# A change to a kernel

A Trainium2 kernel in Tile for eight cores. Each change is traced through the code before it is run; then its result is given, and at the end why.

## The inputs

From the reference program:

~~~python
kernel_name = 'mk_prb_d2_jaxref_r8_03e24e'
~~~

The reference program's inputs, by name, type and shape, before any split over the cores:

~~~text
L0_attn_x: bfloat16 [8, 256, 128]
L0_attn_Wq: bfloat16 [128, 128]
L0_attn_bq: bfloat16 [128]
L0_attn_Wk: bfloat16 [128, 128]
L0_attn_bk: bfloat16 [128]
L0_attn_Wv: bfloat16 [128, 128]
L0_attn_bv: bfloat16 [128]
L0_attn_Wo: bfloat16 [128, 128]
L0_attn_bo: bfloat16 [128]
L0_ffn_gate_w: bfloat16 [8, 128]
L0_ffn_experts_gate_up: bfloat16 [8, 352, 128]
L0_ffn_experts_down: bfloat16 [8, 128, 176]
L0_ffn_shared_gate_w: bfloat16 [352, 128]
L0_ffn_shared_up_w: bfloat16 [352, 128]
L0_ffn_shared_down_w: bfloat16 [128, 352]
L0_ffn_shared_expert_gate_w: bfloat16 [1, 128]
L1_attn_Wq: bfloat16 [128, 1024]
L1_attn_bq: bfloat16 [1024]
L1_attn_Wkv: bfloat16 [128, 256]
L1_attn_bkv: bfloat16 [256]
L1_attn_Wo: bfloat16 [1024, 128]
L1_ffn_wg_red: bfloat16 [16, 128]
L1_ffn_wg: bfloat16 [8, 16]
L1_ffn_w1: bfloat16 [8, 128, 512]
L1_ffn_b1: bfloat16 [8, 512]
L1_ffn_w2: bfloat16 [8, 512, 128]
L1_ffn_b2: bfloat16 [8, 128]
~~~

## The kernel

This version passes the check below.

~~~python
import math
from contextlib import ExitStack
import numpy as np
import concourse.bass as bass
from concourse import mybir
import ml_dtypes
AF = mybir.ActivationFunctionType
ALU = mybir.AluOpType
BF = mybir.dt.bfloat16
HF = mybir.dt.float16
F32 = mybir.dt.float32
I32 = mybir.dt.int32
AX = mybir.AxisListType
EN = mybir.EngineType
NEG = -1.0e30
CAP = 64
NDYN = 3
NS = (8 + NDYN) * CAP
def input_shard_spec():
    return {"L0_attn_x": (("core_a", "core_b", "hbm"), None, None)}
class _Table:
    def __init__(self):
        self.parts, self.at, self.n = [], {}, 0
    def add(self, name, a, kind="f16"):
        a = np.asarray(a, np.float32)
        full = np.zeros((128, a.shape[1]), np.float32)
        full[: a.shape[0]] = a
        if kind == "f16":
            bits = full.astype(np.float16).view(np.uint16)
        elif kind == "bf16":
            bits = full.astype(ml_dtypes.bfloat16).view(np.uint16)
        else:
            bits = full.view(np.uint16)
        self.at[name] = (self.n, bits.shape[1], kind)
        self.parts.append(bits)
        self.n += bits.shape[1]
        if self.n % 2:
            self.parts.append(np.zeros((128, 1), np.uint16))
            self.n += 1
    def array(self):
        return np.ascontiguousarray(np.concatenate(self.parts, 1)).view(np.float16)
    def views(self, tile):
        dts = {"f16": HF, "bf16": BF, "f32": F32}
        out = {}
        for k, (o, n, kind) in self.at.items():
            ap = tile[:, o:o + n]
            out[k] = ap if kind == "f16" else ap.bitcast(dts[kind])
        return out
def _tables():
    p = np.arange(128)
    ta = _Table()
    eye = np.eye(128, dtype=np.float32)
    ta.add("ident", eye)
    ta.add("nident", -eye)
    h = np.arange(16)
    i, j = h % 4, h // 4
    ta.add("hm", (p[:, None] // 8 == h), "f32")
    ta.add("aug", (p[:, None] == 32 * j + 8 * ((i + 1) % 4)), "f32")
    tb = _Table()
    q, k = p[:, None], p[None, :]
    tb.add("mask_qk", np.where(k <= q, 0.0, NEG), "bf16")
    tb.add("mask_kq", np.where(q <= k, 0.0, NEG), "bf16")
    tb.add("ones", np.ones((128, 128)))
    tb.add("triu", (q < k))
    pos = np.arange(256, dtype=np.float32)[:, None]
    inv = np.exp(-math.log(10000.0) * np.arange(0, 128, 2, dtype=np.float32) / 128).astype(np.float32)
    ang = pos * inv[None, :]
    pe = np.zeros((256, 128), np.float32)
    pe[:, 0::2] = np.sin(ang)
    pe[:, 1::2] = np.cos(ang)
    tb.add("peT", np.ascontiguousarray(pe.T))
    e = np.arange(8)
    tb.add("lte", (e[:, None] < e[None, :]))
    tb.add("lti", (e[:, None] <= e[None, :]))
    tb.add("lt64", 64.0 * (e[:, None] < e[None, :]))
    tb.add("eidx", e[:, None])
    tb.add("iota64", np.broadcast_to(64.0 * np.arange(1, 4), (128, 3)))
    tb.add("offs", np.concatenate([0.0 * e, 64.0 * e, 512.0 - 64.0 - 64.0 * e])[None, :])
    tb.add("rev", np.broadcast_to(8.0 - e, (128, 8)))
    tb.add("iotab", np.broadcast_to(np.array([0, 1, 2, 99]), (128, 4)))
    tb.add("slot", p[:, None] + 128.0 * np.arange(6)[None, :], "f32")
    tb.add("iota", np.broadcast_to(np.arange(NS), (128, NS)))
    return ta, tb
def kernel(tc, ins, outs):
    nc = tc.nc
    out = outs[0]
    V, S_, G, T = nc.vector, nc.scalar, nc.gpsimd, nc.tensor
    ta, tb = _tables()
    ta_d = nc.inline_tensor(ta.array(), name="ta")
    tb_d = nc.inline_tensor(tb.array(), name="tb")
    with (
        nc.allow_non_contiguous_dma(reason="small weights"),
        nc.allow_low_precision(reason="16-bit operands"),
        tc.sbuf_pool(name="w", bufs=1) as wp,
        tc.sbuf_pool(name="work", bufs=2) as kp,
        tc.psum_pool(name="ps_s", bufs=2) as ps_s,
        tc.psum_pool(name="ps_st", bufs=2) as ps_st,
        tc.psum_pool(name="ps_o", bufs=1) as ps_o,
        tc.psum_pool(name="ps_m", bufs=3) as ps_m,
        ExitStack() as stack,
    ):
        stack.enter_context(tc.manual_schedule(engines={EN.PE, EN.Activation, EN.DVE, EN.SP, EN.Pool}))
        cnt = [0]
        def sb(shape, dt=BF, name=None, pool=wp, **kw):
            cnt[0] += 1
            return pool.tile(list(shape), dt, name=name or f"t{cnt[0]}", **kw)
        def pm(shape, dt=F32, pool=ps_m, tag="m"):
            cnt[0] += 1
            return pool.tile(list(shape), dt, name=f"pm{cnt[0]}", tag=tag)
        def mm(o, l, r, start=False):
            T.matmul(o, l, r, start=start, stop=True, skip_group_check=True)
        def col(ap):
            return ap.rearrange("(o c) -> o c", o=1)
        x_in = sb([128, 2, 128], name="x_in")
        tat = sb([128, ta.n], HF, name="tat")
        w0 = sb([128, 4, 128], name="w0")
        rg = sb([9, 128], name="rg")
        rb = sb([2, 128], name="rb")
        rc_ = sb([11, 128], name="rc_")
        bo = sb([128, 128], name="bo")
        guT = sb([128, 2816], name="guT")
        suT = sb([128, 2, 352], name="suT")
        dS = sb([128, 3, 128], name="dS")
        nc.sync.dma_start(out=x_in[:], in_=ins["L0_attn_x"][0].rearrange("(p t) c -> p t c", t=2))
        nc.scalar.dma_start(out=tat[:], in_=ta_d[:])
        nc.sync.dma_start(out=w0[:, 1, :], in_=ins["L0_attn_Wk"][:, :])
        nc.scalar.dma_start(out=w0[:, 0, :], in_=ins["L0_attn_Wq"][:, :])
        nc.gpsimd.dma_start(out=rb[0:1, :], in_=col(ins["L0_attn_bq"]))
        nc.gpsimd.dma_start(out=rb[1:2, :], in_=col(ins["L0_attn_bk"]))
        nc.gpsimd.dma_start(out=rg[8:9, :], in_=ins["L0_ffn_shared_expert_gate_w"][:, :])
        G.memset(bo[:].bitcast(F32), 0.0)
        nc.gpsimd.dma_start(out=bo[0:1, :], in_=col(ins["L0_attn_bo"]))
        nc.sync.dma_start(out=rg[0:8, :], in_=ins["L0_ffn_gate_w"][:, :])
        S_.preload_act_table_set("silu_and_others")
        nc.sync.dma_start_transpose(out=guT[:], in_=ins["L0_ffn_experts_gate_up"].rearrange("e i h -> (e i) h"))
        nc.sync.dma_start(out=w0[:, 2, :], in_=ins["L0_attn_Wv"][:, :])
        for w, nm in enumerate(("shared_gate_w", "shared_up_w")):
            nc.sync.dma_start_transpose(out=suT[:, w, :], in_=ins["L0_ffn_" + nm][:, :])
        nc.sync.dma_start(out=w0[:, 3, :], in_=ins["L0_attn_Wo"][:, :])
        nc.sync.dma_start(out=rc_[0:2, :], in_=ins["L1_attn_bkv"].rearrange("(h d) -> h d", d=128))
        nc.sync.dma_start(out=rc_[2:3, :], in_=col(ins["L0_attn_bv"]))
        nc.sync.dma_start(out=rc_[3:11, :], in_=ins["L1_attn_bq"].rearrange("(h d) -> h d", d=128))
        dnr = ins["L0_ffn_experts_down"].rearrange("e h i -> (e h) i")
        dA = sb([128, 8, 128], name="dA")
        dB = sb([128, 7, 128], name="dB")
        dC = sb([128, 8, 128], name="dC")
        nc.sync.dma_start_transpose(out=dA[:].rearrange("p e h -> p (e h)"), in_=dnr[:, 0:128])
        A = ta.views(tat)
        ident, nident = A["ident"], A["nident"]
        eps = sb([128, 1], F32, name="eps")
        V.memset(eps[:], 1e-5)
        junk = sb([128, 256], HF, name="junk")
        V.memset(junk[:].bitcast(F32), 0.0)
        mhalf = sb([128, 2], F32, name="mhalf")
        V.memset(mhalf[:], -0.5)
        onesb = sb([128, 128], HF, name="onesb")
        V.memset(onesb[:], 1.0)
        mx = sb([128, 4, 2, 128], HF, name="mx")
        V.memset(mx[:].bitcast(F32), 0.0)
        v0 = sb([128, 2, 16, 9], HF, name="v0")
        V.memset(v0[:, :, :, 8:9], 1.0)
        obank = ps_o.tile([128, 512], F32, name="obank", tag="o")
        fill = [True]
        def warm(n, bank=None):
            for _ in range(n):
                if bank is None:
                    mm(obank[:, 384:512], junk[:, 0:128], junk[:, 128:256], start=fill[0])
                    fill[0] = False
                else:
                    mm(bank[:], junk[:, 0:128], junk[:, 128:256], start=True)
        warm(32)
        def stats(src, tag):
            st = sb([128, 2, 6], F32, name=f"st{tag}")
            mv = sb([128, 2, 2], F32, name=f"mv{tag}")
            for t in range(2):
                V.bn_stats(st[:, t, :], src[:, t, :])
            for t in range(2):
                V.bn_aggr(mv[:, t, :], st[:, t, :])
            return mv
        def normalise(src, mv, rs, tag, dst):
            xn = sb([128, 2, 128], HF, name=f"xn{tag}")
            for t in range(2):
                V.tensor_scalar(xn[:, t, :], src[:, t, :], mv[:, t, 0:1], rs[:, t:t + 1], ALU.subtract, ALU.mult)
            pt = pm([128, 2, 128], HF)
            for t in range(2):
                T.transpose(pt[:, t, :], xn[:, t, :], ident)
            V.tensor_copy(dst, pt[:])
            return xn
        mv0 = stats(x_in, "0")
        rs0 = sb([128, 2], F32, name="rs0")
        ve0 = sb([128, 2], F32, name="ve0")
        V.tensor_scalar(ve0[:], mv0[:, :, 1], 1e-5, None, ALU.add)
        G.tensor_tensor(rs0[:], ve0[:], mhalf[:], ALU.pow)
        xnT = sb([128, 256], HF, name="xnT")
        xn = normalise(x_in, mv0, rs0, "0", xnT[:].rearrange("c (t p) -> c t p", t=2))
        pgw = pm([128, 9])
        mm(pgw[:], rg[:], ident[0:9, 0:9], start=True)
        gwT = sb([128, 9], name="gwT")
        S_.copy(gwT[:], pgw[:])
        pb0 = pm([128, 2])
        mm(pb0[:], rb[:], ident[0:2, 0:2], start=True)
        b0 = sb([128, 2], F32, name="b0")
        S_.copy(b0[:], pb0[:])
        warm(4)
        hh = sb([128, 4, 12, CAP], HF, name="hh")
        pq = pm([128, 256])
        mm(pq[:], w0[:, 0, :], xnT[:], start=True)
        pk = pm([128, 256])
        mm(pk[:], w0[:, 1, :], xnT[:], start=True)
        qT0 = sb([128, 256], HF, name="qT0")
        kT0 = sb([128, 256], HF, name="kT0")
        kx = sb([128, 16, 256], HF, name="kx")
        V.tensor_scalar(qT0[:], pq[:], b0[:, 0:1], None, ALU.add)
        S_.activation(kT0[:], pk[:], AF.Identity, bias=b0[:, 1:2])
        pl = pm([128, 2, 9])
        for t in range(2):
            mm(pl[:, t, :], xnT[:, t * 128:(t + 1) * 128], gwT[:], start=(t == 0))
        warm(18)
        lg = sb([128, 2, 9], F32, name="lg")
        S_.copy(lg[:], pl[:])
        def mask_k(eng, i, j):
            h = 4 * j + i
            eng.tensor_scalar(kx[:, h, :], kT0[:], A["hm"][:, h:h + 1], A["aug"][:, h:h + 1], ALU.mult, ALU.add)
        heads = [(i, j) for i in range(4) for j in range(4)]
        for n in range(2):
            mask_k(V, *heads[n])
        for n in range(2, 16):
            mask_k(G, *heads[n])
        sc0 = 1.0 / math.sqrt(8.0)
        po = obank[:, 0:288].rearrange("p (t h d) -> p t h d", t=2, h=16)
        on = sb([128, 2, 16, 8], HF, name="on")
        qm = sb([128, 4, 256], HF, name="qm")
        def l0_s(i, j):
            pss = ps_s.tile([128, 2, 256], F32, name=f"s{i}{j}", tag="s")
            for qt in range(2):
                mm(pss[:, qt, :], qT0[:, qt * 128:(qt + 1) * 128], kx[:, 4 * j + i, :], start=(qt == 0))
            return pss
        def l0_m(i, j, pss):
            V.reduce_max(mx[:, i, :, 32 * j + 8 * ((i + 1) % 4)], pss[:], axis=AX.X)
        def l0_neg(i, on_act):
            pn = pm([128, 256])
            if on_act:
                mm(pn[:], ident, qT0[:], start=True)
            for qt in range(2):
                mm(pn[:, qt * 128:(qt + 1) * 128], mx[:, i, qt, :], nident, start=(not on_act and qt == 0))
            if on_act:
                S_.copy(qm[:, i, :], pn[:])
            else:
                V.tensor_tensor(qm[:, i, :], qT0[:], pn[:], ALU.add)
        pTs = {}
        po2 = []
        def l0_exp(i, j):
            pst = ps_st.tile([128, 2, 256], F32, name=f"st{i}{j}", tag="st")
            for kt in range(2):
                mm(pst[:, kt, :], kx[:, 4 * j + i, kt * 128:(kt + 1) * 128], qm[:, i, :], start=(kt == 0))
            pT = sb([128, 2, 256], name=f"pT{i}{j}", pool=kp, tag="pT", bufs=3)
            S_.activation(pT[:], pst[:], AF.Exp, scale=sc0)
            pTs[i, j] = pT
        def l0_pv(i, j):
            h = 4 * j + i
            if (i, j) == (3, 0):
                po2.append(pm([128, 2, 4, 9]))
            pT = pTs.pop((i, j))
            for qt in range(2):
                for kt in range(2):
                    o = po[:, qt, h, :] if i < 3 else po2[0][:, qt, j, :]
                    mm(o, pT[:, kt, qt * 128:(qt + 1) * 128], v0[:, kt, h, :],
                       start=(i in (0, 3) and j == 0 and qt == 0 and kt == 0))
        def l0_norm(lo, hi):
            n = hi - lo
            rec = sb([128, 2, 4, n], F32, name=f"rec{lo}")
            po5 = po.rearrange("p t (j i) d -> p t j i d", i=4)
            on5 = on[:].rearrange("p t (j i) d -> p t j i d", i=4)
            src = po5[:, :, :, lo:hi, :] if lo < 3 else po2[0][:].unsqueeze(3)
            V.reciprocal(rec[:], src[:, :, :, :, 8])
            for t in range(2):
                V.tensor_tensor(on5[:, t, :, lo:hi, :], src[:, t, :, :, 0:8],
                                rec[:, t].unsqueeze(3).to_broadcast([128, 4, n, 8]), ALU.mult)
        hT = sb([128, 15, 256], HF, name="hT")
        sg = sb([128, 15, 256], HF, name="sg")
        xw = sb([128, 9, 256], HF, name="xw")
        def up(o, which, c, src):
            if c < 8:
                e = c
                mm(o[:, :], guT[:, e * 352 + 176 * which:e * 352 + 176 * which + 128], src(e), start=True)
            elif c < 12:
                for s in range(2):
                    e = 2 * (c - 8) + s
                    f = e * 352 + 176 * which + 112
                    mm(o[64 * s:64 * s + 64, :], guT[:, f:f + 64], src(e), start=True)
            else:
                mm(o[:, :], suT[:, which, 112 * (c - 12):112 * (c - 12) + 128], src(8), start=True)
        PAIRS = [(0, 2), (2, 2), (4, 2), (6, 2), (8, 2), (10, 2), (12, 2), (14, 1)]
        def ffn_g(p):
            c, n = PAIRS[p]
            pg = pm([128, n, 256], pool=ps_st, tag="st")
            for s in range(n):
                up(pg[:, s, :], 0, c + s, lambda e: xnT[:])
            S_.activation(sg[:, c:c + n, :], pg[:], AF.Silu)
        def ffn_u(p):
            c, n = PAIRS[p]
            pu = pm([128, n, 256], pool=ps_s, tag="s")
            for s in range(n):
                up(pu[:, s, :], 1, c + s, lambda e: xw[:, e, :])
            V.tensor_tensor(hT[:, c:c + n, :], sg[:, c:c + n, :], pu[:], ALU.mult)
        def down(pa, p):
            c0, n = PAIRS[p]
            for c in range(c0, c0 + n):
                for t in range(2):
                    ts = slice(t * 128, (t + 1) * 128)
                    if c < 8:
                        l, r = hT[0:112, c, ts], dA[0:112, c, :]
                    elif c < 12:
                        l, r = hT[:, c, ts], dB[:, 2 * (c - 8), :]
                    else:
                        k = 112 if c < 14 else 128
                        l, r = hT[0:k, c, ts], dS[0:k, c - 12, :]
                    mm(pa[:, t, :], l, r)
        top = sb([128, 2, 8], F32, name="top")
        for t in range(2):
            V.max(top[:, t, :], lg[:, t, 0:8])
        ex = sb([128, 2, 9], F32, name="ex")
        V.tensor_copy(ex[:, :, 8:9], lg[:, :, 8:9])
        V.tensor_tensor(ex[:, :, 0:8], lg[:, :, 0:8], top[:, :, 0:1].to_broadcast([128, 2, 8]), ALU.subtract)
        th = sb([128, 2, 9], F32, name="th")
        S_.activation(th[:], ex[:], AF.Tanh, scale=0.5)
        msk = sb([128, 2, 8], F32, name="msk")
        V.tensor_tensor(msk[:], lg[:, :, 0:8], top[:, :, 1:2].to_broadcast([128, 2, 8]), ALU.is_ge)
        s00 = l0_s(0, 0)
        l0_m(0, 0, s00)
        num = sb([128, 2, 9], F32, name="num")
        V.tensor_scalar(num[:], th[:], 1.0, None, ALU.add)
        den = sb([128, 2, 8], F32, name="den")
        V.tensor_scalar(den[:], th[:, :, 0:8], -1.0, 1.0, ALU.mult, ALU.add)
        V.reciprocal(den[:], den[:])
        s01 = l0_s(0, 1)
        ffn_g(0)
        ffn_g(1)
        l0_m(0, 1, s01)
        ee = sb([128, 2, 8], F32, name="ee")
        V.tensor_tensor(ee[:], num[:, :, 0:8], den[:], ALU.mult)
        wt = sb([128, 2, 9], HF, name="wt")
        V.tensor_scalar(wt[:, :, 8:9], num[:, :, 8:9], 0.5, None, ALU.mult)
        ssum = sb([128, 2], F32, name="ssum")
        V.reduce_sum(ssum[:], ee[:], axis=AX.X)
        V.tensor_tensor(ee[:], ee[:], msk[:], ALU.mult)
        V.reciprocal(ssum[:], ssum[:])
        s02 = l0_s(0, 2)
        ffn_g(2)
        V.tensor_tensor(wt[:, :, 0:8], ee[:], ssum[:].unsqueeze(2).to_broadcast([128, 2, 8]), ALU.mult)
        l0_m(0, 2, s02)
        ffn_g(3)
        s03 = l0_s(0, 3)
        pwt = pm([9, 2, 128], HF)
        for t in range(2):
            T.transpose(pwt[:, t, :], wt[:, t, :], ident)
        wT = sb([9, 256], HF, name="wT")
        S_.copy(wT[:], pwt[:].rearrange("e t n -> e (t n)"))
        wd = tc.dram_tile([9, 256], HF, name="wd")
        wb = sb([128, 9, 256], HF, name="wb")
        nc.sync.dma_start(out=wd[:, :], in_=wT[:])
        for lo, hi in ((0, 3), (3, 9)):
            nc.sync.dma_start(out=wb[:, lo:hi, :], in_=wd[lo:hi, :].partition_broadcast(128))
        nc.sync.dma_start_transpose(out=dB[:].rearrange("p e h -> p (e h)"), in_=bass.AP(
            tensor=dnr.tensor, offset=dnr.offset + 112, ap=[[176, 896], [1, 128]]))
        nc.sync.dma_start_transpose(out=dC[:].rearrange("p e h -> p (e h)"), in_=dnr[:, 48:176])
        b1s = sb([128, 512], name="b1s")
        b2f = sb([128, 128], name="b2f")
        G.memset(b1s[:], 0.0)
        G.memset(b2f[:], 0.0)
        for e in range(9):
            G.tensor_tensor(xw[:, e, :], xnT[:], wb[:, e, :], ALU.mult)
        l0_m(0, 3, s03)
        ffn_g(4)
        s10 = l0_s(1, 0)
        l0_m(1, 0, s10)
        pv = pm([128, 2, 128])
        for t in range(2):
            mm(pv[:, t, :], xnT[:, t * 128:(t + 1) * 128], w0[:, 2, :], start=(t == 0))
        S_.copy(v0[:, :, :, 0:8], pv[:].rearrange("p t (h d) -> p t h d", d=8))
        ffn_g(5)
        s11 = l0_s(1, 1)
        l0_neg(0, False)
        l0_m(1, 1, s11)
        ffn_g(6)
        prc = pm([128, 11])
        mm(prc[:], rc_[:], ident[0:11, 0:11], start=True)
        bc = sb([128, 11], F32, name="bc")
        V.tensor_copy(bc[:], prc[:])
        bk1 = sb([128, 1], F32, name="bk1")
        G.tensor_scalar(bk1[:], bc[:, 0:1], 1.0 / math.sqrt(128.0), None, ALU.mult)
        bkv1, bq1 = bc[:, 0:2], bc[:, 3:11]
        bvh = sb([128, 1], HF, name="bvh")
        V.tensor_copy(bvh[:], prc[:, 2:3])
        s12 = l0_s(1, 2)
        l0_m(1, 2, s12)
        ffn_g(7)
        s13 = l0_s(1, 3)
        l0_m(1, 3, s13)
        S_.preload_act_table_set("natural_log_exp_and_others")
        wgr = sb([16, 128], name="wgr")
        nc.sync.dma_start(out=wgr[:], in_=ins["L1_ffn_wg_red"][:, :])
        wg = sb([8, 16], name="wg")
        nc.sync.dma_start(out=wg[:], in_=ins["L1_ffn_wg"][:, :])
        tbt = sb([128, tb.n], HF, name="tbt")
        nc.sync.dma_start(out=tbt[:], in_=tb_d[:])
        B = tb.views(tbt)
        wkv1 = sb([128, 256], name="wkv1")
        nc.sync.dma_start(out=wkv1[:], in_=ins["L1_attn_Wkv"][:, :])
        wq1 = sb([128, 1024], name="wq1")
        nc.sync.dma_start(out=wq1[:], in_=ins["L1_attn_Wq"][:, :])
        wo1 = sb([128, 8, 128], name="wo1")
        nc.sync.dma_start(out=wo1[:], in_=ins["L1_attn_Wo"].rearrange("(h d) e -> d h e", d=128))
        for j in range(3):
            nc.sync.dma_start_transpose(out=dS[:, j, :], in_=ins["L0_ffn_shared_down_w"][:, 112 * j:112 * j + 128])
        nc.sync.dma_start(out=b1s[0:8, :], in_=ins["L1_ffn_b1"][:, :])
        nc.sync.dma_start(out=b2f[0:8, :], in_=ins["L1_ffn_b2"][:, :])
        w1 = sb([128, 8, 512], name="w1")
        nc.sync.dma_start(out=w1[:], in_=ins["L1_ffn_w1"].rearrange("e c f -> c e f"))
        w2 = sb([128, 8, 4, 128], name="w2")
        nc.sync.dma_start(out=w2[:], in_=ins["L1_ffn_w2"].rearrange("e (p k) c -> p e k c", k=4))
        G.tensor_copy(dB[64:128, 0:7:2, :], dC[64:128, 1:8:2, :])
        P1 = sb([128, 8, 384], HF, name="P1")
        peq = sb([128, 8, 256], HF, name="peq")
        for h in range(8):
            G.tensor_scalar(peq[:, h, :], B["peT"], bq1[:, h:h + 1], None, ALU.add)
        oT1 = sb([128, 8, 256], HF, name="oT1")
        E64 = sb([128, 12, CAP], HF, name="E64")
        G.memset(E64[:], 0.0)
        G.tensor_copy(E64[0:8, 0:8, :], ident[0:8, 0:8].unsqueeze(2).to_broadcast([8, 8, CAP]))
        pa = pm([128, 2, 128])
        for t in range(2):
            mm(pa[:, t, :], ident, x_in[:, t, :], start=(t == 0))
            mm(pa[:, t, :], onesb[:], bo[:])
        l0_m(*heads[8], l0_s(*heads[8]))
        for n, (i, j) in enumerate(heads):
            if n == 0:
                l0_exp(i, j)
            if n < 7:
                l0_m(*heads[9 + n], l0_s(*heads[9 + n]))
            if n > 0:
                l0_exp(i, j)
            if n in (1, 5, 9):
                l0_neg(1 + n // 4, n < 9)
            if n == 2:
                for t in range(2):
                    mm(pa[:, t, :], bvh[:].to_broadcast([128, 128]), w0[:, 3, :])
            if 7 <= n < 15:
                ffn_u(n - 7)
            if n >= 9:
                down(pa, n - 9)
            if n > 1:
                l0_pv(*heads[n - 2])
            if n == 15:
                l0_norm(0, 3)
            if n == 6:
                wgf = sb([8, 16], F32, name="wgf")
                ss = sb([8, 1], F32, name="ss")
                V.tensor_tensor(wgf[:], wg[:], wg[:], ALU.mult)
                V.reduce_sum(ss[:], wgf[:], axis=AX.X)
                V.tensor_scalar(ss[:], ss[:], 1e-8, None, ALU.max)
            if n == 8:
                S_.activation(ss[:], ss[:], AF.Ln)
                S_.activation(ss[:], ss[:], AF.Exp, scale=-0.5)
                wgu = sb([8, 16], HF, name="wgu")
                V.tensor_scalar(wgu[:], wg[:], ss[:], None, ALU.mult)
            if n == 10:
                pgu = pm([16, 8])
                mm(pgu[:], wgu[:], ident[0:8, 0:8], start=True)
                wguT = sb([16, 8], HF, name="wguT")
                V.tensor_copy(wguT[:], pgu[:])
            if n == 12:
                pgm = pm([128, 8])
                mm(pgm[:], wgr[:], wguT[:], start=True)
                gm = sb([128, 8], HF, name="gm")
                V.tensor_copy(gm[:], pgm[:])
        l0_pv(*heads[14])
        down(pa, 7)
        l0_pv(*heads[15])
        l0_norm(3, 4)
        fb = pm([128, 128])
        warm(8, fb)
        pot = [pm([128, 128], HF, pool=(ps_s, ps_st)[t], tag=("s", "st")[t]) for t in range(2)]
        oT = [sb([128, 128], HF, name=f"oT{t}") for t in range(2)]
        for t in range(2):
            T.transpose(pot[t][:], on[:, t].rearrange("p h d -> p (h d)"), ident)
        S_.copy(oT[0][:], pot[0][:])
        V.tensor_copy(oT[1][:], pot[1][:])
        warm(3, fb)
        x1 = sb([128, 2, 128], F32, name="x1")
        st1 = sb([128, 2, 6], F32, name="st1")
        mv1 = sb([128, 2, 2], F32, name="mv1")
        xc = sb([128, 2, 128], HF, name="xc")
        dg = sb([128, 2, 128], HF, name="dg")
        for t in range(2):
            mm(pa[:, t, :], oT[t][:], w0[:, 3, :])
        for t in range(2):
            V.bn_stats(st1[:, t, :], pa[:, t, :])
        for t in range(2):
            V.bn_aggr(mv1[:, t, :], st1[:, t, :])
        for t in range(2):
            V.tensor_scalar(xc[:, t, :], pa[:, t, :], mv1[:, t, 0:1], None, ALU.subtract)
        warm(20, fb)
        rs1 = sb([128, 2], F32, name="rs1")
        ve1 = sb([128, 2], F32, name="ve1")
        S_.activation(ve1[:], mv1[:, :, 1], AF.Ln, bias=eps[:])
        S_.activation(rs1[:], ve1[:], AF.Exp, scale=-0.5)
        ynT = sb([128, 256], HF, name="ynT")
        yn = sb([128, 2, 128], HF, name="yn")
        V.tensor_scalar(dg[:, 0, :], ident, rs1[:, 0:1], None, ALU.mult)
        S_.mul(dg[:, 1, :], ident, rs1[:, 1:2])
        pyn = [pm([128, 128]), pm([128, 128], pool=ps_s, tag="s")]
        for t in range(2):
            mm(pyn[t][:], xc[:, t, :], dg[:, t, :], start=True)
        warm(4, fb)
        S_.copy(ynT[:, 0::2], pyn[0][:])
        V.tensor_copy(ynT[:, 1::2], pyn[1][:])
        for t in range(2):
            G.tensor_scalar(yn[:, t, :], xc[:, t, :], rs1[:, t:t + 1], None, ALU.mult)
        qT = sb([128, 8, 256], HF, name="qT")
        k1 = sb([128, 256], HF, name="k1")
        v1 = sb([128, 2, 128], HF, name="v1")
        sc1 = 1.0 / math.sqrt(128.0)
        def q_pair(h, on_act, pool=ps_m, tag="m"):
            pq1 = pm([128, 2, 256], pool=pool, tag=tag)
            for s in range(2):
                mm(pq1[:, s, :], wq1[:, (h + s) * 128:(h + s + 1) * 128], ynT[:], start=(s == 0))
            if on_act:
                mm(pq1[:], ident, peq[:, h:h + 2, :])
                S_.copy(qT[:, h:h + 2, :], pq1[:])
            else:
                V.tensor_tensor(qT[:, h:h + 2, :], peq[:, h:h + 2, :], pq1[:], ALU.add)
        GR = [(1, 0, 2), (1, 2, 2), (0, 0, 4), (1, 4, 2), (1, 6, 2), (0, 4, 4)]
        nm = sb([128, 16], F32, name="nm")
        rsum = sb([128, 16], F32, name="rsum")
        Pq = sb([128, 6, 512], HF, name="Pq")
        ss_ = {}
        def gcol(g):
            return sum(n for _, _, n in GR[:g])
        def scores(g):
            qt, h0, n = GR[g]
            w = 512 // n
            pool, tag = ((ps_s, "s"), (ps_st, "st"))[g % 2]
            pss = pm([128, n, w], pool=pool, tag=tag)
            for s in range(n):
                mm(pss[:, s, :], qT[:, h0 + s, qt * 128:qt * 128 + 128], k1[:, 0:w], start=(s == 0))
            mm(pss[:, :, w - 128:w], ident, B["mask_qk"].unsqueeze(1).to_broadcast([128, n, 128]))
            ss_[g] = pss
        def rowmax(g):
            c, n = gcol(g), GR[g][2]
            V.reduce_max(nm[:, c:c + n], ss_[g][:], axis=AX.X, negate=True)
        def expo(g):
            c, n = gcol(g), GR[g][2]
            w = 512 // n
            for s in range(n):
                S_.activation(Pq[:, g, s * w:(s + 1) * w], ss_[g][:, s, :], AF.Exp, bias=nm[:, c + s:c + s + 1],
                              accum_out=rsum[:, c + s:c + s + 1])
        def recip(g):
            c, n = gcol(g), GR[g][2]
            V.reciprocal(rsum[:, c:c + n], rsum[:, c:c + n])
        def scale(g, eng, rec=True):
            c, n = gcol(g), GR[g][2]
            w = 512 // n
            if eng is V and rec:
                recip(g)
            for s in range(n):
                p = Pq[:, g, s * w:(s + 1) * w]
                eng.tensor_scalar(p, p, rsum[:, c + s:c + s + 1], None, ALU.mult)
        pts = {}
        def turn(g):
            n = GR[g][2]
            w = 512 // n
            pt = pm([128, n, w], HF)
            for s in range(n):
                for kt in range(w // 128):
                    o = w - 128 * (kt + 1)
                    lo = s * w + kt * 128
                    T.transpose(pt[:, s, o:o + 128], Pq[:, g, lo:lo + 128], ident)
            pts[g] = pt
        def turned(g, on_act):
            qt, h0, n = GR[g]
            src = pts[g][:]
            if qt == 0:
                dst = P1[:, h0:h0 + 4, 128:256]
            else:
                base = P1[:, h0:h0 + 2, 0:128]
                dst = bass.AP(tensor=base.tensor, offset=base.offset, ap=[base.ap[0], [384, 2], [256, 2], [1, 128]])
                src = src.rearrange("p s (b q) -> p s b q", b=2)
            (S_.copy if on_act else V.tensor_copy)(dst, src)
        def l1_o(h, on_act):
            po1 = pm([128, 2, 256])
            for s in range(2):
                mm(po1[:, s, :], v1[:, 0, :], P1[:, h + s, 128:384], start=(s == 0))
            for s in range(2):
                mm(po1[:, s, 128:256], v1[:, 1, :], P1[:, h + s, 0:128])
            if on_act:
                S_.activation(oT1[:, h:h + 2, :], po1[:], AF.Identity, bias=bkv1[:, 1:2])
            else:
                V.tensor_scalar(oT1[:, h:h + 2, :], po1[:], bkv1[:, 1:2], None, ALU.add)
        acc = obank[:, 0:256].rearrange("p (t c) -> p t c", t=2)
        first = [True]
        def l1_proj(h):
            for t in range(2):
                mm(acc[:, t, :], oT1[:, h, t::2], wo1[:, h, :], start=first[0])
                first[0] = False
        xg = sb([128, NS], HF, name="xg")
        def gather(lo, hi, on_act=False):
            pxg = pm([128, hi - lo])
            for t in range(2):
                mm(pxg[:], yn[:, t, :], D[:, t, lo:hi], start=(t == 0))
            (S_.copy if on_act else V.tensor_copy)(xg[:, lo:hi], pxg[:])
        ups = {}
        def up_bias(b0_, n, k, pool, tag):
            ph = pm([128, n * CAP], pool=pool, tag=tag)
            mm(ph[:], b1s[:, k::4], E64f[:, b0_ * CAP:(b0_ + n) * CAP], start=True)
            ups[b0_, k] = ph
        def up_main(b0_, n, m, k):
            ph = ups[b0_, k]
            for b in range(b0_, b0_ + m):
                mm(ph[:, (b - b0_) * CAP:(b - b0_ + 1) * CAP], w1k(b, k), xg[:, b * CAP:(b + 1) * CAP])
            S_.activation(hh[:, k, b0_:b0_ + n, :].rearrange("p b s -> p (b s)"), ph[:], AF.Gelu)
        E64f = E64[:].rearrange("e b s -> e (b s)")
        pk1 = pm([128, 256])
        mm(pk1[:], wkv1[:, 0:128], ynT[:], start=True)
        mm(pk1[:], ident, B["peT"])
        S_.activation(k1[:], pk1[:], AF.Identity, bias=bk1[:], scale=sc1)
        pq1 = [pm([128, 2, 128], pool=(ps_m, ps_s)[t], tag="ms"[t]) for t in range(2)]
        for t in (1, 0):
            for h in range(2):
                mm(pq1[t][:, h, :], wq1[:, h * 128:(h + 1) * 128], ynT[:, 128 * t:128 * t + 128], start=(h == 0))
            if t == 1:
                V.tensor_tensor(qT[:, 0:2, 128:256], peq[:, 0:2, 128:256], pq1[1][:], ALU.add)
        mm(pq1[0][:], ident, peq[:, 0:2, 0:128])
        S_.copy(qT[:, 0:2, 0:128], pq1[0][:])
        S_.copy(x1[:], pa[:])
        q_pair(2, False, ps_st, "st")
        scores(0)
        pl1 = pm([128, 2, 8], pool=ps_s, tag="s")
        for t in range(2):
            mm(pl1[:, t, :], ynT[:, t::2], gm[:], start=(t == 0))
        rowmax(0)
        m1 = sb([128, 2], F32, name="m1")
        V.reduce_max(m1[:], pl1[:], axis=AX.X)
        scores(1)
        l1 = sb([128, 2, 8], F32, name="l1")
        V.tensor_tensor(l1[:], pl1[:], m1[:].unsqueeze(2).to_broadcast([128, 2, 8]), ALU.subtract)
        rowmax(1)
        rev = B["rev"].unsqueeze(1).to_broadcast([128, 2, 8])
        ohr = sb([128, 2, 8], HF, name="ohr")
        V.scalar_tensor_tensor(ohr[:], l1[:], 0.0, rev, ALU.is_ge, ALU.mult)
        expo(0)
        scores(2)
        q_pair(4, True)
        rowmax(2)
        om = sb([128, 2], HF, name="om")
        V.reduce_max(om[:], ohr[:], axis=AX.X)
        q_pair(6, False)
        oh = sb([128, 2, 8], HF, name="oh")
        V.tensor_tensor(oh[:], om[:].unsqueeze(2).to_broadcast([128, 2, 8]), rev, ALU.is_equal)
        recip(0)
        scale(0, G)
        expo(1)
        scores(3)
        pcn = pm([8, 1])
        for t in range(2):
            mm(pcn[:], oh[:, t, :], B["ones"][:, 0:1], start=(t == 0))
        rowmax(3)
        expo(2)
        cmp = sb([8, 3], HF, name="cmp")
        V.tensor_tensor(cmp[:], B["iota64"][0:8, :], pcn[:].to_broadcast([8, 3]), ALU.is_lt)
        scores(4)
        nb = sb([8, 1], HF, name="nb")
        V.reduce_sum(nb[:], cmp[:], axis=AX.X)
        rowmax(4)
        recip(1)
        scale(1, G)
        expo(3)
        scores(5)
        prk = pm([128, 2, 3, 8])
        for t in range(2):
            mm(prk[:, t], onesb[:], B["offs"], start=(t == 0))
            mm(prk[:, t, 0, :], B["triu"], oh[:, t, :])
        mm(prk[:, 1, 0, :], B["ones"], oh[:, 0, :])
        for t in range(2):
            mm(prk[:, t, 2, :], nb[:].to_broadcast([8, 128]), B["lt64"][0:8, :])
        pbs = pm([8, 2])
        mm(pbs[:, 0:1], B["lte"][0:8, :], nb[:], start=True)
        mm(pbs[:, 1:2], B["lti"][0:8, :], nb[:])
        warm(16)
        rowmax(5)
        expo(4)
        expo(5)
        px = sb([128, 2, 3, 8], F32, name="px")
        V.tensor_tensor(px[:], prk[:], oh[:].unsqueeze(2).to_broadcast([128, 2, 3, 8]), ALU.mult)
        pr = sb([128, 2, 3], F32, name="pr")
        V.reduce_sum(pr[:], px[:], axis=AX.X)
        ps = sb([128, 2], F32, name="ps")
        V.scalar_tensor_tensor(ps[:], pr[:, :, 0], 64.0, pr[:, :, 2], ALU.is_ge, ALU.mult)
        V.tensor_tensor(pr[:, :, 1], pr[:, :, 0], pr[:, :, 1], ALU.add)
        bs = sb([8, 2], F32, name="bs")
        V.tensor_copy(bs[:], pbs[:])
        V.tensor_tensor(ps[:], ps[:], pr[:, :, 1], ALU.add)
        Eg = sb([8, 4], HF, name="Eg")
        V.tensor_scalar(Eg[:], B["iotab"][0:8, :], bs[:, 0:1], None, ALU.is_ge)
        D = sb([128, 2, NS], HF, name="D")
        for t in range(2):
            V.tensor_scalar(D[:, t, :], B["iota"], ps[:, t:t + 1], None, ALU.is_equal)
        psh = sb([128, 2], HF, name="psh")
        V.tensor_copy(psh[:], ps[:])
        E = sb([8, 4], HF, name="E")
        V.scalar_tensor_tensor(E[:], B["iotab"][0:8, :], bs[:, 1:2], Eg[:], ALU.is_lt, ALU.mult)
        recip(2)
        scale(2, G)
        up_bias(0, 8, 0, ps_st, "st")
        warm(8)
        up_bias(0, 8, 1, ps_s, "s")
        e1 = sb([128, 2, 8], F32, name="e1")
        gather(0, 256)
        S_.activation(e1[:], l1[:], AF.Exp)
        S_.preload_act_table_set("gelu_and_others")
        gather(256, 512)
        ppb = pm([128, 2, 128])
        for t in range(2):
            mm(ppb[:, t, :], psh[:, t:t + 1].to_broadcast([128, 128]), ident, start=(t == 0))
        pei = pm([1, 4], pool=ps_s, tag="s")
        mm(pei[:], B["eidx"][0:8, :], E[:], start=True)
        ei = sb([1, 4], I32, name="ei")
        V.tensor_copy(ei[:], pei[:])
        V.tensor_copy(E64[0:8, 8:12, :], E[:].unsqueeze(2).to_broadcast([8, 4, CAP]))
        pbc = sb([128, 256], HF, name="pbc")
        V.tensor_copy(pbc[:], ppb[:].rearrange("p t n -> p (t n)"))
        up_bias(0, 8, 2, ps_st, "st")
        w1d = sb([128, NDYN, 512], name="w1d")
        w2d = sb([128, NDYN, 4, 128], name="w2d")
        for b in range(NDYN):
            e = nc.sync.value_load(ei[0:1, b:b + 1], min_val=0, max_val=7)
            nc.sync.dma_start(out=w1d[:, b, :], in_=ins["L1_ffn_w1"][bass.ds(e, 1)].rearrange("o c f -> c (o f)"))
            nc.sync.dma_start(out=w2d[:, b], in_=ins["L1_ffn_w2"][bass.ds(e, 1)].rearrange("o (p k) c -> p (o k) c", k=4))
        def w1k(b, k):
            return w1[:, b, k::4] if b < 8 else w1d[:, b - 8, k::4]
        def w2k(b, k):
            return w2[:, b, k, :] if b < 8 else w2d[:, b - 8, k, :]
        y = sb([128, 6, 128], HF, name="y")
        DT = sb([128, 6, 256], HF, name="DT")
        def ffn1_bias(py, b0_, n):
            for j in range(n // 2):
                lo = (b0_ + 2 * j) * CAP
                mm(py[:, j, :], E64f[:, lo:lo + 128], b2f[:], start=(j == 0))
        def ffn1_down(py, b0_, m, k):
            for b in range(b0_, b0_ + m):
                h = 64 * (b % 2)
                mm(py[h:h + 64, (b - b0_) // 2, :], hh[:, k, b, :], w2k(b, k))
        def slots(j):
            return G.tensor_scalar(DT[:, j, :], pbc[:], B["slot"][:, j:j + 1], None, ALU.is_equal)
        s1 = sb([128, 2], F32, name="s1")
        sc = sb([128, 2], F32, name="sc")
        for g in (3, 4):
            recip(g)
        scale(4, G)
        for j in range(6):
            hold = slots(j)
        up_main(0, 8, 8, 0)
        turn(0)
        scale(3, V, False)
        turned(0, False)
        up_main(0, 8, 8, 1)
        pv1 = pm([128, 2, 128])
        for t in range(2):
            mm(pv1[:, t, :], ynT[:, 128 * t:128 * t + 128], wkv1[:, 128:256], start=(t == 0))
        V.tensor_copy(v1[:], pv1[:])
        up_main(0, 8, 8, 2)
        up_bias(0, 8, 3, ps_s, "s")
        turn(2)
        up_main(0, 8, 8, 3)
        turned(2, False)
        pyA = pm([128, 4, 128], pool=ps_st, tag="st")
        ffn1_bias(pyA, 0, 8)
        turn(1)
        turned(1, False)
        scale(5, V)
        gather(512, NS)
        for k in range(3):
            ffn1_down(pyA, 0, 8, k)
        turn(3)
        turned(3, False)
        l1_o(0, True)
        turn(4)
        turned(4, False)
        ups2 = []
        for j in range(2):
            pool, tag = ((ps_s, "s"), (ps_st, "st"))[j]
            ph = pm([128, 2, 4 * CAP], pool=pool, tag=tag)
            for i in range(2):
                mm(ph[:, i, :], b1s[:, 2 * j + i::4], E64f[:, 8 * CAP:12 * CAP], start=(i == 0))
            ups2.append(ph)
        ffn1_down(pyA, 0, 8, 3)
        l1_o(2, True)
        turn(5)
        turned(5, False)
        V.tensor_copy(y[:, 0:4, :], pyA[:])
        def over_main(j):
            ph = ups2[j]
            for i in range(2):
                for b in range(8, 8 + NDYN):
                    mm(ph[:, i, (b - 8) * CAP:(b - 7) * CAP], w1k(b, 2 * j + i), xg[:, b * CAP:(b + 1) * CAP])
            S_.activation(hh[:, 2 * j:2 * j + 2, 8:12, :].rearrange("p k b s -> p k (b s)"), ph[:], AF.Gelu)
        over_main(0)
        for h in range(2):
            l1_proj(h)
        over_main(1)
        l1_o(4, False)
        for h in range(2, 4):
            l1_proj(h)
        l1_o(6, True)
        pyB = pm([128, 2, 128], pool=ps_s, tag="s")
        ffn1_bias(pyB, 8, 4)
        for h in range(4, 6):
            l1_proj(h)
        V.reduce_sum(s1[:], e1[:], axis=AX.X)
        V.reciprocal(sc[:], s1[:])
        pcb = [pm([128, 128]) for t in range(2)]
        for k in range(4):
            ffn1_down(pyB, 8, NDYN, k)
        for t in range(2):
            for j in range(4):
                mm(pcb[t][:], DT[:, j, t * 128:(t + 1) * 128], y[:, j, :], start=(j == 0))
        for h in range(6, 8):
            l1_proj(h)
        xs = sb([128, 2, 128], F32, name="xs")
        V.tensor_tensor(xs[:], acc[:], x1[:], ALU.add)
        S_.copy(y[:, 4:6, :], pyB[:])
        mine = sb([128, 2, 128], name="mine")
        for t in range(2):
            for j in range(4, 6):
                mm(pcb[t][:], DT[:, j, t * 128:(t + 1) * 128], y[:, j, :])
        for t in range(2):
            V.scalar_tensor_tensor(mine[:, t, :], pcb[t][:], sc[:, t:t + 1], xs[:, t, :], ALU.mult, ALU.add)
        stack.close()
        tc.hold_ready_signals([list(range(8))], behind=hold.ins)
        ev = [sb([64, 8, 256], name=f"every{i}") for i in range(2)]
        mi = mine[:].rearrange("p t c -> p (t c)")
        with tc.collective(replica_groups=[list(range(8))], shared_outs=[e[:] for e in ev], sems=2) as co:
            for i in range(2):
                co.remote_dma_broadcast_einops(ev[i][:], mi[64 * i:64 * i + 64], remote_sem=co.sems[i],
                                               repeat="R p f -> S p R f")
            for i in range(2):
                co.wait_inc(co.sems[i], 16, acquire=[ev[i][:]])
        for i in range(2):
            nc.sync.dma_start(out=out[:, 128 * i:128 * i + 128, :].rearrange("r (p t) c -> p r (t c)", t=2), in_=ev[i][:])
~~~

## The check

Each version is built for the chip and then run in the instruction-level simulator with its race detector on. The run must end, and the outputs must be finite and agree with the reference within bounds. A version can fail by a data race, a semaphore race, a deadlock, NaN or inf, wrong values, a read of memory that it has not written, or a refusal by the build. The simulator fills memory that was never written with NaN and refuses most reads of bytes that still belong to an earlier tile. Tile gives a tile its slot at its first write; tiles of one tag take their slots in the order in which the code first writes them, while other ready work may be reordered; a deadlock over slots is found when the kernel is built.

## Change 1, to the kernel above

~~~diff
--- before.py
+++ after.py
@@ -425,6 +425,8 @@
         for h in range(8):
             G.tensor_scalar(peq[:, h, :], B["peT"], bq1[:, h:h + 1], None, ALU.add)
         oT1 = sb([128, 8, 256], HF, name="oT1")
+        ohT = sb([128, 256], HF, name="ohT")
+        G.memset(ohT[:], 0.0)
         E64 = sb([128, 12, CAP], HF, name="E64")
         G.memset(E64[:], 0.0)
         G.tensor_copy(E64[0:8, 0:8, :], ident[0:8, 0:8].unsqueeze(2).to_broadcast([8, 8, CAP]))
@@ -650,7 +652,6 @@
         V.scalar_tensor_tensor(ohr[:], l1[:], 0.0, rev, ALU.is_ge, ALU.mult)
         expo(0)
         scores(2)
-        q_pair(4, True)
         rowmax(2)
         om = sb([128, 2], HF, name="om")
         V.reduce_max(om[:], ohr[:], axis=AX.X)
@@ -660,6 +661,7 @@
         recip(0)
         scale(0, G)
         expo(1)
+        q_pair(4, True)
         scores(3)
         pcn = pm([8, 1])
         for t in range(2):
@@ -713,43 +715,31 @@
         scale(2, G)
         up_bias(0, 8, 0, ps_st, "st")
         warm(8)
+        pto = obank[:, 256:384].bitcast(HF)
+        for t in range(2):
+            T.transpose(pto[0:8, t * 128:t * 128 + 128], oh[:, t, :], ident)
+        turn(0)
         up_bias(0, 8, 1, ps_s, "s")
         e1 = sb([128, 2, 8], F32, name="e1")
         gather(0, 256)
         S_.activation(e1[:], l1[:], AF.Exp)
         S_.preload_act_table_set("gelu_and_others")
         gather(256, 512)
-        ppb = pm([128, 2, 128])
-        for t in range(2):
-            mm(ppb[:, t, :], psh[:, t:t + 1].to_broadcast([128, 128]), ident, start=(t == 0))
-        pei = pm([1, 4], pool=ps_s, tag="s")
-        mm(pei[:], B["eidx"][0:8, :], E[:], start=True)
-        ei = sb([1, 4], I32, name="ei")
-        V.tensor_copy(ei[:], pei[:])
         V.tensor_copy(E64[0:8, 8:12, :], E[:].unsqueeze(2).to_broadcast([8, 4, CAP]))
-        pbc = sb([128, 256], HF, name="pbc")
-        V.tensor_copy(pbc[:], ppb[:].rearrange("p t n -> p (t n)"))
         up_bias(0, 8, 2, ps_st, "st")
+        up_bias(0, 8, 3, ps_s, "s")
         w1d = sb([128, NDYN, 512], name="w1d")
         w2d = sb([128, NDYN, 4, 128], name="w2d")
-        for b in range(NDYN):
-            e = nc.sync.value_load(ei[0:1, b:b + 1], min_val=0, max_val=7)
-            nc.sync.dma_start(out=w1d[:, b, :], in_=ins["L1_ffn_w1"][bass.ds(e, 1)].rearrange("o c f -> c (o f)"))
-            nc.sync.dma_start(out=w2d[:, b], in_=ins["L1_ffn_w2"][bass.ds(e, 1)].rearrange("o (p k) c -> p (o k) c", k=4))
         def w1k(b, k):
             return w1[:, b, k::4] if b < 8 else w1d[:, b - 8, k::4]
         def w2k(b, k):
             return w2[:, b, k, :] if b < 8 else w2d[:, b - 8, k, :]
         y = sb([128, 6, 128], HF, name="y")
         DT = sb([128, 6, 256], HF, name="DT")
-        def ffn1_bias(py, b0_, n):
-            for j in range(n // 2):
-                lo = (b0_ + 2 * j) * CAP
-                mm(py[:, j, :], E64f[:, lo:lo + 128], b2f[:], start=(j == 0))
         def ffn1_down(py, b0_, m, k):
             for b in range(b0_, b0_ + m):
                 h = 64 * (b % 2)
-                mm(py[h:h + 64, (b - b0_) // 2, :], hh[:, k, b, :], w2k(b, k))
+                mm(py[h:h + 64, (b - b0_) // 2, :], hh[:, k, b, :], w2k(b, k), start=(b0_ == 0 and k == 0 and b < 2))
         def slots(j):
             return G.tensor_scalar(DT[:, j, :], pbc[:], B["slot"][:, j:j + 1], None, ALU.is_equal)
         s1 = sb([128, 2], F32, name="s1")
@@ -757,10 +747,25 @@
         for g in (3, 4):
             recip(g)
         scale(4, G)
+        up_main(0, 8, 8, 0)
+        ppb = pm([128, 2, 128])
+        for t in range(2):
+            mm(ppb[:, t, :], psh[:, t:t + 1].to_broadcast([128, 128]), ident, start=(t == 0))
+        pei = pm([1, 4])
+        mm(pei[:], B["eidx"][0:8, :], E[:], start=True)
+        ei = sb([1, 4], I32, name="ei")
+        V.tensor_copy(ei[:], pei[:])
+        pbc = sb([128, 256], HF, name="pbc")
+        V.tensor_copy(pbc[:], ppb[:].rearrange("p t n -> p (t n)"))
+        es = [nc.sync.value_load(ei[0:1, b:b + 1], min_val=0, max_val=7) for b in range(NDYN)]
+        for src, dst, n in ((ins["L1_ffn_w1"], w1d, 1), (ins["L1_ffn_w2"], w2d, 2)):
+            for b in range(NDYN):
+                if n == 1:
+                    nc.sync.dma_start(out=w1d[:, b, :], in_=src[bass.ds(es[b], 1)].rearrange("o c f -> c (o f)"))
+                else:
+                    nc.sync.dma_start(out=w2d[:, b], in_=src[bass.ds(es[b], 1)].rearrange("o (p k) c -> p (o k) c", k=4))
         for j in range(6):
             hold = slots(j)
-        up_main(0, 8, 8, 0)
-        turn(0)
         scale(3, V, False)
         turned(0, False)
         up_main(0, 8, 8, 1)
@@ -769,31 +774,29 @@
             mm(pv1[:, t, :], ynT[:, 128 * t:128 * t + 128], wkv1[:, 128:256], start=(t == 0))
         V.tensor_copy(v1[:], pv1[:])
         up_main(0, 8, 8, 2)
-        up_bias(0, 8, 3, ps_s, "s")
         turn(2)
         up_main(0, 8, 8, 3)
         turned(2, False)
         pyA = pm([128, 4, 128], pool=ps_st, tag="st")
-        ffn1_bias(pyA, 0, 8)
         turn(1)
         turned(1, False)
         scale(5, V)
         gather(512, NS)
-        for k in range(3):
+        for k in range(4):
             ffn1_down(pyA, 0, 8, k)
         turn(3)
         turned(3, False)
         l1_o(0, True)
         turn(4)
         turned(4, False)
+        V.tensor_copy(ohT[0:8, :], pto[0:8, :])
         ups2 = []
         for j in range(2):
             pool, tag = ((ps_s, "s"), (ps_st, "st"))[j]
-            ph = pm([128, 2, 4 * CAP], pool=pool, tag=tag)
+            ph = pm([128, 2, NDYN * CAP], pool=pool, tag=tag)
             for i in range(2):
-                mm(ph[:, i, :], b1s[:, 2 * j + i::4], E64f[:, 8 * CAP:12 * CAP], start=(i == 0))
+                mm(ph[:, i, :], b1s[:, 2 * j + i::4], E64f[:, 8 * CAP:NS], start=(i == 0))
             ups2.append(ph)
-        ffn1_down(pyA, 0, 8, 3)
         l1_o(2, True)
         turn(5)
         turned(5, False)
@@ -803,7 +806,7 @@
             for i in range(2):
                 for b in range(8, 8 + NDYN):
                     mm(ph[:, i, (b - 8) * CAP:(b - 7) * CAP], w1k(b, 2 * j + i), xg[:, b * CAP:(b + 1) * CAP])
-            S_.activation(hh[:, 2 * j:2 * j + 2, 8:12, :].rearrange("p k b s -> p k (b s)"), ph[:], AF.Gelu)
+            S_.activation(hh[:, 2 * j:2 * j + 2, 8:11, :].rearrange("p k b s -> p k (b s)"), ph[:], AF.Gelu)
         over_main(0)
         for h in range(2):
             l1_proj(h)
@@ -813,7 +816,7 @@
             l1_proj(h)
         l1_o(6, True)
         pyB = pm([128, 2, 128], pool=ps_s, tag="s")
-        ffn1_bias(pyB, 8, 4)
+        mm(pyB[:, 1, :], junk[:, 0:128], junk[:, 128:256], start=True)
         for h in range(4, 6):
             l1_proj(h)
         V.reduce_sum(s1[:], e1[:], axis=AX.X)
@@ -821,11 +824,12 @@
         pcb = [pm([128, 128]) for t in range(2)]
         for k in range(4):
             ffn1_down(pyB, 8, NDYN, k)
+        for h in range(6, 8):
+            l1_proj(h)
         for t in range(2):
             for j in range(4):
                 mm(pcb[t][:], DT[:, j, t * 128:(t + 1) * 128], y[:, j, :], start=(j == 0))
-        for h in range(6, 8):
-            l1_proj(h)
+            mm(pcb[t][:], ohT[:, t * 128:(t + 1) * 128], b2f[:])
         xs = sb([128, 2, 128], F32, name="xs")
         V.tensor_tensor(xs[:], acc[:], x1[:], ALU.add)
         S_.copy(y[:, 4:6, :], pyB[:])
~~~

### Trace

1. Hunks in order.
 - New SBUF tile `ohT` [128,256] HF, zeroed on Pool.
 - `q_pair(4, True)` moves from before `rowmax(2)` to after `expo(1)`; tag "m".
 - New `pto`, an HF view of `obank[:, 256:384]`, takes two transposes of `oh`; `turn(0)` moves up.
 - `ppb`, `pei` and the dynamic loads move after `up_main(0, 8, 8, 0)`; `pei` goes from tag "s" to "m"; `up_bias(0, 8, 3, ...)` moves up.
 - `ffn1_bias` goes; `ffn1_down` gains a `start` term.
 - All four k of `ffn1_down(pyA, ...)` run together; `ohT[0:8]` is copied from `pto`.
 - The overflow width shrinks from 256 to 192 columns; `hh` gets blocks 8:11.
 - `pyB` gets a zero matmul; `pcb` gets a bias matmul; `l1_proj(6)` and `l1_proj(7)` move before the `pcb` sums.

2. `q_pair(4)`. Who reads `qT[:, 4:6, :]` first? GR is (1,0,2),(1,2,2),(0,0,4),(1,4,2),...; `scores(2)` uses heads 0 to 3, and `scores(3)` heads 4 and 5. The move leaves it before `scores(3)`. The ACT copy now follows `expo(1)`, which needs `nm` from `rowmax(1)` and `ss_[1]`, both earlier on DVE and PE. No loop closes.

3. Are "m" slots handed out as a ring? With `turn(0)` holding one slot, `gather(0,256)` the second and `gather(256,512)` the third, a ring would give `ppb` the slot of `turn(0)`. That slot is freed by `turned(0)` on DVE, which stands after `tensor_copy(ei)` and `tensor_copy(pbc)`; these need `pei` and `ppb`. A ring would thus deadlock. The printed code decides: `pa` is an "m" tile live from before the head loop until `S_.copy(x1[:], pa[:])`, while `pn` (n=1, 5, 9), `po2`, `pgu`, `pgm` and `fb` are written in between. More than three tiles pass while `pa` stays, so a released slot is reusable out of turn. Then `ppb` takes the slot of the first gather, freed by its DVE copy, and `pei` that of the second. Both copies precede `ei` on DVE.

4. The "m" run before and after. Before `turn(0)` come `pcn`, `prk`, `pbs`; their readers `cmp`, `px`, `bs` stand earlier on DVE than the gather copies and need nothing later from PE. After `pei`: `pv1` takes the slot of `ppb` or `pei` once `ei` and `pbc` are copied. `turn(2)` takes another, and `turned(0)` frees the third. `turn(1)`, `gather(512, NS)`, `turn(3)` and `l1_o(0)` each find an earlier reader on DVE or ACT. Closed.

5. Tags "s" and "st". After scores: `up_bias` k=0 goes to st (`scores(3)` read by `expo(3)`), k=1 to s (`scores(2)`), k=2 to st (`scores(5)`), k=3 to s (`scores(4)`, read by `expo(4)`). All expos precede Gelu on ACT. Four banks are held, two per tag; nothing else is first written there until `pyA`, which waits for a Gelu on k=0 or k=2, whose matmuls are ahead on PE. `pei` in "s" would have been a third tile; it is now "m". `ups2` takes s and st; `pyB` takes the other s slot, freed by the Gelu of `up_main`. No cycle.

6. `pto`. `obank[:, 256:384]` F32 viewed as HF is 256 columns; transposes write `[0:8, 0:128]` and `[0:8, 128:256]`, each of even length and word aligned. Input `oh[:, t, :]` is [128,8] HF, and the output dtype matches. Does another use of the bank destroy it? `po` covers 0:288 and was read by `l0_norm(0, 3)` long before. The last `warm` without a bank is `warm(8)`, ahead of the transposes on PE, into 384:512. Next is `l1_proj(0)` with `start=True` into columns 0:128: by the Trainium skill's PSUM page a first matmul clears bits of the bank, not data, and in any case the copy `V.tensor_copy(ohT[0:8, :], pto[0:8, :])` stands before it in the code.

7. Does a 2-byte transpose clearing the bits of `obank` harm an open sum? `warm` results are never read, and `acc` opens afterwards with its own start: t=0 clears the bank, t=1 and later writes overwrite first, then add. A PE write beside the DVE read of `pto` would be a bank conflict; Tile serialises same-bank accesses of two engines within one tensor, and DVE's copy needs only `turned(4)` before it, so PE can wait for it. Closed.

8. `pyA` start. k=0, b=0 starts at partitions 0:64, column block 0, clearing bits of quadrants 0 and 1 over the bank; b=1 starts at 64:128 for quadrants 2 and 3. b=2 to 7 find clear bits and overwrite blocks 1 to 3; k=1 to 3 add. No start falls later than data in the same quadrants. All 128x512 elements are written before `tensor_copy(y[:, 0:4, :], pyA)`.

9. `pyB`. `mm(pyB[:, 1, :], junk..., start=True)` writes zeros on all partitions of block 1 (`junk` was memset) and clears the bits of block 0. For `b0_=8` the new start term is false. b=8 overwrites 0:64 of block 0, b=9 64:128 of block 0, b=10 adds to zeros in 0:64 of block 1; 64:128 of block 1 stays zero. So `S_.copy(y[:, 4:6, :], pyB[:])` reads only written, finite data.

10. Overflow shapes. `ph` is [128,2,192] F32, 1536 bytes, one bank. The bias operand `E64f[:, 512:704]` has 192 columns. i=0 starts, i=1 overwrites on clear bits. `hh[..., 8:11, :]` flattens to 192, matching. Block 11 of `hh` is no longer written; is it read? `ffn1_down(pyB, 8, NDYN, k)` runs b=8, 9, 10 only. Not read.

11. Is the bias still right? Earlier every slot received its expert's row of `b2f`, then each token gathered its one slot through DT. Now `pcb[t]` adds `ohT[:, t*128:...]` transposed times `b2f`: column t*128+p is `oh[p, t, :]`, the same token order as `pbc` from `psh[:, t]`. `oh` has one 1 per token, since `rev` values are distinct. Rows 8:128 of both `ohT` and `b2f` are zero. Each token has a slot: 256 tokens in blocks of 64 need at most three overflow blocks, so the old and new sums agree. The scaling by `sc` still follows.

12. `pcb` accumulation: j=0 starts, j=1 to 3 add, the bias adds, j=4, 5 add; each `pcb[t]` has its own bank. HF stationary with bf16 moving data is the mixture that `E64f` with `b2f` already had. `ohT` rows 0:8 are written by DVE after the Pool memset, before PE reads them.

13. Dynamic loads. `es` holds three values read from `ei` on SP; the w1 loop then the w2 loop index `es[b]`. `ei` is copied from `pei` earlier in code. Destinations `w1d[:, b, :]` and `w2d[:, b]` are all filled, and first read in `over_main` and `ffn1_down(pyB...)`. `w1k` for b<8 touches only `w1`, so `up_main(0, ...)` ahead of the loads is safe.

14. Names. `slots` uses `pbc`, which is now assigned before the first call; `ffn1_bias` has no remaining call; `hold` is still set. Pool runs `scale(4, G)`, then `slots`, which wait for `pbc`; `pbc` needs `ppb`, which follows `up_main(0)`, which needs `xg`. Pool's `scale(0)` precedes this, so moved `turn(0)` is fed. `scale(2)` precedes it too, so `turn(2)` is fed. The new tile costs 512 bytes per partition.

15. No fault was found. The riskiest new access is `pto` in the shared `obank`, closed by the DVE copy into `ohT` standing before `l1_proj`; next is `ppb` behind a held `turn(0)`, closed by out-of-turn slot reuse. The forecast is a pass.

Verdict before the run: it passes the check (chance of passing: 88 in 100).

### Result

The version passed the check.

## Why change 1 passed

A near version read memory that it had not written, or went out of bounds:

~~~text
concourse.bass_interp.WorkerFailure: Worker process crashed during simulation: 1 (exit code 1), 2 (exit code 1), 3 (exit code 1), 4 (exit code 1), 5 (exit code 1), 6 (exit code 1), 7 (exit code 1), 8 (exit code 1)
Worker 1 raised RuntimeError: Attempt to read data for psum tensor pm209_1233 (id: 111) accessed memory that's potentially conflicting with
- pm184_1004 (line 109, id: 94)
(The other workers' errors are in this exception's `raised`, and on stderr.)
~~~

From that version to this one:

~~~diff
--- before.py
+++ after.py
@@ -740,5 +740,5 @@
             for b in range(b0_, b0_ + m):
                 h = 64 * (b % 2)
-                mm(py[h:h + 64, (b - b0_) // 2, :], hh[:, k, b, :], w2k(b, k), start=(k == 0 and b < b0_ + 2))
+                mm(py[h:h + 64, (b - b0_) // 2, :], hh[:, k, b, :], w2k(b, k), start=(b0_ == 0 and k == 0 and b < 2))
         def slots(j):
             return G.tensor_scalar(DT[:, j, :], pbc[:], B["slot"][:, j:j + 1], None, ALU.is_equal)
@@ -817,4 +817,5 @@
         l1_o(6, True)
         pyB = pm([128, 2, 128], pool=ps_s, tag="s")
+        mm(pyB[:, 1, :], junk[:, 0:128], junk[:, 128:256], start=True)
         for h in range(4, 6):
             l1_proj(h)
~~~

The place that could most easily have broken is the unwritten quarter of `pyB`. `NDYN` is 3, so `ffn1_down(pyB, 8, NDYN, k)` runs b = 8, 9, 10: block 0 gets partitions 0:64 and 64:128, block 1 only 0:64. Yet `S_.copy(y[:, 4:6, :], pyB[:])` reads all of it. In the kernel before the change, `ffn1_bias(pyB, 8, 4)` wrote both blocks on all 128 partitions; the change removes it.

`mm(pyB[:, 1, :], junk[:, 0:128], junk[:, 128:256], start=True)` takes its place: `junk` is zero, so block 1 becomes zeros, and the start clears the bank's bits in all four quadrants. By the PSUM page, b = 8 and 9 at k = 0 then overwrite block 0, b = 10 adds onto zeros, and later k add. The narrowed `start=(b0_ == 0 and k == 0 and b < 2)` keeps b = 8 and 9 from clearing those bits again.

The near version lacked that matmul and started at b = 8 and 9. Its message reports a read of psum tensor `pm209_1233` that may conflict with the earlier `pm184_1004`: `sb` and `pm` both raise `cnt`, and in this code `pyB` is made 25 calls after the tile of `up_bias(0, 8, 3, ps_s, "s")`, in the same tag, as 209 follows 184. So the read is of `pyB` at the ACT copy, with block 1, partitions 64:128 still that older tile's bytes. The rule, that most reads of bytes still belonging to an earlier tile are refused, comes from the check, and the message shows this read among them.

The trace in hindsight. Step 9 decided it: it lists b = 8, 9, 10, sees that block 1, partitions 64:128 gets only the zeros from `junk`, and closes the read by `S_.copy`. Step 8 closes the matching start for `pyA`, where b runs 0 to 7 and fills the bank.

Step 3 rests on an inference about slot reuse, drawn from `pa` staying live in tag "m" while other tiles pass; the clean build agrees with its finding that `ppb` is not stuck behind `turn(0)`. Step 7 leans on Tile ordering PE and DVE on one bank; the run reported no conflict there. What the chip does on that bank was not run.

To carry over. When a change removes a matmul that covered a whole PSUM tile, list the partitions and columns the remaining writes reach against what the copy out reads, and check that the replacing start comes before the sums it must not clear.
